# A change to a kernel

A Trainium2 kernel in Tile for eight cores. Each change is traced through the code before it is run; then its result is given, and at the end why.

## The inputs

From the reference program:

~~~python
kernel_name = 'mk_seq_preln_d1_jaxref_r4_2655cb'
~~~

The reference program's inputs, by name, type and shape, before any split over the cores:

~~~text
L0_attn_x: bfloat16 [8, 1024, 256]
L0_attn_W_dt: bfloat16 [256, 256]
L0_attn_b_dt: bfloat16 [256]
L0_attn_W_B: bfloat16 [8, 256]
L0_attn_W_C: bfloat16 [8, 256]
L0_attn_A_log: bfloat16 [256, 8]
L0_attn_D_param: bfloat16 [256]
L0_ffn_gate_w: bfloat16 [15, 256]
L0_ffn_fc1_w: bfloat16 [15, 512, 256]
L0_ffn_fc1_b: bfloat16 [15, 512]
L0_ffn_geglu_mult: bfloat16 [15, 256]
L0_ffn_fc2_w: bfloat16 [15, 256, 256]
L0_ffn_fc2_b: bfloat16 [15, 256]
L0_ffn_s_fc1_w: bfloat16 [1024, 256]
L0_ffn_s_fc1_b: bfloat16 [1024]
L0_ffn_s_geglu_mult: bfloat16 [512]
L0_ffn_s_fc2_w: bfloat16 [256, 512]
L0_ffn_s_fc2_b: bfloat16 [256]
~~~

## The kernel

This version passes the check below.

~~~python
import concourse.tile as tile
from concourse import mybir
from concourse import bass
from concourse.masks import make_identity, make_upper_triangular
from contextlib import ExitStack
AF = mybir.ActivationFunctionType
OP = mybir.AluOpType
F32 = mybir.dt.float32
BF = mybir.dt.bfloat16
AX = mybir.AxisListType
L, D, N, E, F, FS = 1024, 256, 8, 15, 256, 512
NT = L // 128
CH = [(0, 256), (256, 256), (512, 256), (768, 128), (896, 128)]
LD = [(0, 256), (256, 256), (512, 256), (768, 256)]
GRP = [0, 0, 1, 1]
CAP = [160, 128]
GTOK = [512, 384]
NCH = len(CH)
def input_shard_spec():
    return {"L0_attn_x": (("core_a", "core_b", "hbm"), None, None)}
def kernel(tc, ins, outs):
    nc = tc.nc
    out = outs[0]
    ins = {k: (v[:, :, :] if len(v.shape) == 3 else v[:, :] if len(v.shape) == 2 else v[:]) for k, v in ins.items()}
    x = ins["L0_attn_x"]
    with ExitStack() as es:
        cp = es.enter_context(tc.sbuf_pool(name="const", bufs=1))
        sm = es.enter_context(tc.sbuf_pool(name="small", bufs=4))
        rt = es.enter_context(tc.sbuf_pool(name="route", bufs=2))
        ps = es.enter_context(tc.psum_pool(name="psmm", bufs=4))
        pa = es.enter_context(tc.psum_pool(name="psacc", bufs=2))
        p2 = es.enter_context(tc.psum_pool(name="pssm", bufs=1))
        dr = es.enter_context(tc.tile_pool(name="dram", bufs=1, space=bass.MemoryType.DRAM))
        pl_ = es.enter_context(tc.psum_pool(name="pstl", bufs=1))
        wk = es.enter_context(tc.sbuf_pool(name="wk", bufs=2))
        nc.scalar.preload_act_table_set("softplus")
        xs = cp.tile([128, NT, D], BF, name="xs")
        for g in range(2):
            js = slice(g * 4, (g + 1) * 4)
            nc.sync.dma_start(out=xs[:, js], in_=x[0, g * 512:(g + 1) * 512].rearrange("(j p) d -> p j d", p=128))
        wbc = cp.tile([32, D], BF, name="wbc")
        wdt = cp.tile([128, 2, D], BF, name="wdt")
        ve = cp.tile([4, 128], BF, name="ve")
        alog = cp.tile([128, 2, N], BF, name="alog")
        nc.scalar.dma_start(out=wdt[:], in_=ins["L0_attn_W_dt"].rearrange("(h p) d -> p h d", p=128))
        nc.scalar.dma_start(out=wbc[0:8, :], in_=ins["L0_attn_W_B"])
        nc.scalar.dma_start(out=wbc[8:16, :], in_=ins["L0_attn_W_C"])
        nc.scalar.dma_start(out=wbc[16:31, :], in_=ins["L0_ffn_gate_w"])
        nc.scalar.dma_start(out=ve[0:2, :], in_=ins["L0_attn_b_dt"].rearrange("(h p) -> h p", p=128))
        nc.scalar.dma_start(out=ve[2:4, :], in_=ins["L0_attn_D_param"].rearrange("(h p) -> h p", p=128))
        nc.scalar.dma_start(out=alog[:], in_=ins["L0_attn_A_log"].rearrange("(h p) n -> p h n", p=128))
        ident = cp.tile([128, 128], BF, name="ident")
        make_identity(nc, ident[:])
        tri = cp.tile([128, 128], BF, name="tri")
        make_upper_triangular(nc, tri[:], val=1.0, diag=False)
        ones = cp.tile([128, 128], BF, name="ones")
        nc.gpsimd.memset(ones[:], 1.0)
        mhalf = cp.tile([128, NT], F32, name="mhalf")
        nc.gpsimd.memset(mhalf[:], -0.5)
        c_, r_ = (0.1 + 0.001) / 2, (0.1 - 0.001) / 2
        kt = 0.5 / (r_ + 1e-8)
        cb = cp.tile([128, 1], F32, name="cb")
        nc.gpsimd.memset(cb[:], -c_ * kt)
        ioE = cp.tile([128, E], F32, name="ioE")
        for e in range(E):
            nc.gpsimd.memset(ioE[:, e:e + 1], float(e))
        zt = cp.tile([128, 512], BF, name="zt")
        nc.gpsimd.memset(zt[:], 0.0)
        pwm = ps.tile([128, 512], F32, name="pwm", tag="mm")
        for i in range(14):
            nc.tensor.matmul(pwm[:], lhsT=zt[:, 0:128], rhs=zt[:], start=True, stop=True)
        mv = cp.tile([128, NT, 2], F32, name="mv")
        rstd = cp.tile([128, NT], F32, name="rstd")
        xln = rt.tile([128, NT, D], BF, name="xln", tag="xn", bufs=1)
        xlnT = cp.tile([128, 2, L], BF, name="xlnT")
        wdtT = cp.tile([128, 2, D], BF, name="wdtT")
        wbcT = cp.tile([128, 2, 32], BF, name="wbcT")
        bcT = cp.tile([16, L], BF, name="bcT")
        bcd = dr.tile([16, L], BF, name="bcd")
        dt = cp.tile([128, 2, L], F32, name="dt")
        vf = cp.tile([128, 4], F32, name="vf")
        pt = ps.tile([128, 4], BF, name="pv", tag="mm")
        nc.tensor.transpose(pt[:], ve[:], ident[0:4, 0:4])
        nc.vector.tensor_copy(vf[:], pt[:])
        pt = ps.tile([128, 2, D], BF, name="pt", tag="mm")
        for h in range(2):
            for g in range(2):
                nc.tensor.transpose(pt[:, h, g * 128:(g + 1) * 128], wdt[:, g, h * 128:(h + 1) * 128], ident[:])
        nc.scalar.copy(wdtT[:], pt[:])
        pt = ps.tile([128, 2, 32], BF, name="pt", tag="mm")
        for h in range(2):
            nc.tensor.transpose(pt[:, h, 0:31], wbc[0:31, h * 128:(h + 1) * 128], ident[0:31, 0:31])
        nc.scalar.copy(wbcT[:, :, 0:31], pt[:, :, 0:31])
        sp = None
        for g in range(2):
            js = slice(g * 4, (g + 1) * 4)
            sl = slice(g * 512, (g + 1) * 512)
            for j in range(g * 4, (g + 1) * 4):
                st = sm.tile([128, 6], F32, name="st")
                nc.vector.bn_stats(st[:], xs[:, j, :])
                nc.vector.bn_aggr(mv[:, j, :], st[:])
            nc.vector.tensor_scalar(out=rstd[:, js], in0=mv[:, js, 1], scalar1=1e-5, scalar2=None, op0=OP.add)
            nc.gpsimd.tensor_tensor(out=rstd[:, js], in0=rstd[:, js], in1=mhalf[:, js], op=OP.pow)
            for j in range(g * 4, (g + 1) * 4):
                nc.vector.tensor_scalar(out=xln[:, j, :], in0=xs[:, j, :], scalar1=mv[:, j, 0:1], scalar2=rstd[:, j:j + 1],
                                        op0=OP.subtract, op1=OP.mult)
            pt = ps.tile([128, 2, 512], BF, name="pt", tag="mm")
            for h in range(2):
                for jj in range(4):
                    nc.tensor.transpose(pt[:, h, jj * 128:(jj + 1) * 128], xln[:, g * 4 + jj, h * 128:(h + 1) * 128], ident[:])
            nc.vector.tensor_copy(xlnT[:, 0, sl], pt[:, 0])
            nc.scalar.copy(xlnT[:, 1, sl], pt[:, 1])
            pb = pa.tile([16, 512], F32, name="pb", tag="acc")
            for h in range(2):
                nc.tensor.matmul(pb[:], lhsT=wbcT[:, h, 0:16], rhs=xlnT[:, h, sl], start=h == 0, stop=h == 1)
            nc.vector.tensor_copy(bcT[:, sl], pb[:])
            nc.sync.dma_start(out=bcd[:, sl], in_=bcT[:, sl])
            for h in range(2):
                pz = ps.tile([128, 512], F32, name="pz", tag="mm")
                for k in range(2):
                    nc.tensor.matmul(pz[:], lhsT=wdtT[:, k, h * 128:(h + 1) * 128], rhs=xlnT[:, k, sl], start=k == 0, stop=k == 1)
                sp = nc.scalar.activation(out=dt[:, h, sl], in_=pz[:], func=AF.Softplus, bias=vf[:, h:h + 1])
        As = cp.tile([128, 2, N], F32, name="As")
        Ar = cp.tile([128, 2, N], F32, name="Ar")
        dtx = cp.tile([128, 2, L], BF, name="dtx")
        with tc.issue_after(sp.ins):
            nc.scalar.activation(out=As[:], in_=alog[:], func=AF.Tanh, scale=0.5 / (5.0 + 1e-8))
            nc.scalar.activation(out=As[:], in_=As[:], func=AF.Exp, scale=10.0)
            kA = -0.5 / (8.0 + 1e-8)
            nc.vector.tensor_scalar(out=Ar[:], in0=As[:], scalar1=kA, scalar2=None, op0=OP.mult)
            for g in range(2):
                sl = slice(g * 512, (g + 1) * 512)
                nc.scalar.activation(out=dt[:, :, sl], in_=dt[:, :, sl], func=AF.Tanh, scale=kt, bias=cb[:])
                nc.vector.tensor_scalar(out=dt[:, :, sl], in0=dt[:, :, sl], scalar1=r_ / 0.5, scalar2=c_, op0=OP.mult, op1=OP.add)
                nc.vector.tensor_tensor(out=dtx[:, :, sl], in0=dt[:, :, sl], in1=xlnT[:, :, sl], op=OP.mult)
        dgD = cp.tile([128, 2, 128], BF, name="dgD")
        for h in range(2):
            nc.gpsimd.tensor_scalar(out=dgD[:, h, :], in0=ident[:], scalar1=vf[:, 2 + h:3 + h], scalar2=None, op0=OP.mult)
        def load_bc(c):
            t0, TC = LD[c]
            sl = slice(t0, t0 + TC)
            BB = wk.tile([128, N, TC], BF, name="BB")
            CC = wk.tile([128, N, TC], BF, name="CC")
            nc.sync.dma_start(out=BB[:], in_=bcd[0:8, sl].partition_broadcast(128))
            i = nc.sync.dma_start(out=CC[:], in_=bcd[8:16, sl].partition_broadcast(128))
            return BB, CC, i
        bc = [load_bc(0), load_bc(1)]
        vl = cp.tile([102, 128], BF, name="vl")
        b2 = cp.tile([16, D], BF, name="b2")
        s1T = cp.tile([128, 2, 2 * FS], BF, name="s1T")
        s2T = cp.tile([128, 4, D], BF, name="s2T")
        w1T = cp.tile([128, E, 2, 2 * F], BF, name="w1T")
        w2T = cp.tile([128, E, 2, D], BF, name="w2T")
        xsds, ysds = [], []
        for g in range(2):
            xsds.append(dr.tile([E * CAP[g] + GTOK[g], D], BF, name=f"xsd{g}"))
            ysds.append(dr.tile([E * CAP[g] + GTOK[g], D], BF, name=f"ysd{g}"))
        def zero(g):
            rows = E * CAP[g] // 120 // 2
            return nc.sync.dma_start(out=xsds[g][0:E * CAP[g], :].rearrange("(p j r) d -> p j (r d)", p=120, r=2),
                                     in_=zt[0:120].unsqueeze(1).to_broadcast([120, rows, 512]))
        with tc.issue_after(bc[1][2].ins):
            nc.sync.dma_start(out=vl[0:60, :], in_=ins["L0_ffn_fc1_b"].rearrange("e (q p) -> (e q) p", p=128))
            nc.sync.dma_start(out=vl[60:90, :], in_=ins["L0_ffn_geglu_mult"].rearrange("e (q p) -> (e q) p", p=128))
            nc.sync.dma_start(out=vl[90:98, :], in_=ins["L0_ffn_s_fc1_b"].rearrange("(q p) -> q p", p=128))
            nc.sync.dma_start(out=vl[98:102, :], in_=ins["L0_ffn_s_geglu_mult"].rearrange("(q p) -> q p", p=128))
            nc.sync.dma_start(out=b2[0:15, :], in_=ins["L0_ffn_fc2_b"])
            nc.sync.dma_start(out=b2[15:16, :], in_=ins["L0_ffn_s_fc2_b"].rearrange("(a d) -> a d", a=1))
            zl = zero(0)
            nc.sync.dma_start_transpose(out=s1T[:], in_=ins["L0_ffn_s_fc1_w"])
            nc.sync.dma_start_transpose(out=s2T[:], in_=ins["L0_ffn_s_fc2_w"])
        def weights(e0, e1):
            for e in range(e0, e1):
                nc.sync.dma_start_transpose(out=w1T[:, e], in_=ins["L0_ffn_fc1_w"][e])
                i = nc.sync.dma_start_transpose(out=w2T[:, e], in_=ins["L0_ffn_fc2_w"][e])
            return i
        with tc.issue_after(zl.ins):
            wi = weights(0, 5)
        vlf = cp.tile([128, 102], F32, name="vlf")
        ptv = ps.tile([128, 102], BF, name="ptv", tag="mm")
        nc.tensor.transpose(ptv[:], vl[:], ident[0:102, 0:102])
        nc.vector.tensor_copy(vlf[:], ptv[:])
        x2 = cp.tile([128, NT, D], F32, name="x2")
        xn = rt.tile([128, NT, D], BF, name="xn", bufs=1)
        x2nT = cp.tile([128, 2, L], BF, name="x2nT")
        hprev = [None, None]
        mv2 = cp.tile([128, NT, 2], F32, name="mv2")
        rs2 = cp.tile([128, NT], F32, name="rs2")
        das, dbs, hhs, hcs, pys = {}, {}, {}, {}, {}
        def da(c, h):
            t0, TC = LD[c]
            sl = slice(t0, t0 + TC)
            d = wk.tile([128, N * TC], F32, name="da", bufs=4)
            v = d[:].rearrange("p (s n t) -> p s n t", s=2, n=N) if c == 3 else d[:].rearrange("p (s n t) -> p s n t", s=1, n=N)
            for n in range(N):
                nc.scalar.activation(out=v[:, :, n, :], in_=dt[:, h, sl].rearrange("p (s t) -> p s t", s=v.shape[1]), func=AF.Tanh, scale=Ar[:, h, n:n + 1])
            nc.scalar.activation(out=d[:], in_=d[:], func=AF.Exp, scale=8.0 / 0.5)
            das[c, h] = v
            if c == 3:
                das[4, h] = v[:, 1:2]
        def dbx(c, h):
            t0, TC = LD[c]
            sl = slice(t0, t0 + TC)
            d = wk.tile([128, N * TC], BF, name="db")
            if c == 3:
                v = d[:].rearrange("p (s n t) -> p s n t", s=2, n=N)
                for i in range(2):
                    nc.vector.tensor_tensor(out=v[:, i], in0=bc[c][0][:, :, i * 128:(i + 1) * 128],
                                            in1=dtx[:, h, t0 + i * 128:t0 + (i + 1) * 128].unsqueeze(1).to_broadcast([128, N, 128]), op=OP.mult)
                dbs[4, h] = v[:, 1:2]
            else:
                v = d[:].rearrange("p (s n t) -> p s n t", s=1, n=N)
                nc.vector.tensor_tensor(out=v[:, 0], in0=bc[c][0][:], in1=dtx[:, h, sl].unsqueeze(1).to_broadcast([128, N, TC]), op=OP.mult)
            dbs[c, h] = v
        def scan(c, h):
            TC = CH[c][1]
            a, b = das[c, h][:, 0], dbs[c, h][:, 0]
            if c > 0:
                t8 = sm.tile([128, N], F32, name="t8")
                nc.vector.tensor_tensor(out=t8[:], in0=a[:, :, 0], in1=hprev[h][:], op=OP.mult)
                nc.vector.tensor_tensor(out=b[:, :, 0], in0=b[:, :, 0], in1=t8[:], op=OP.add)
            nc.vector.memset(a[:, :, 0:1], 0.0)
            hh = wk.tile([128, N, TC], BF, name="hh", bufs=2)
            nc.vector.tensor_tensor_scan(out=hh[:].rearrange("p n t -> p (n t)"), data0=a.rearrange("p n t -> p (n t)"),
                                         data1=b.rearrange("p n t -> p (n t)"), initial=0.0, op0=OP.mult, op1=OP.add)
            if c < NCH - 1:
                hl = sm.tile([128, N], BF, name=f"hl{h}")
                nc.vector.tensor_copy(hl[:], hh[:, :, TC - 1])
                hprev[h] = hl
            hhs[c, h] = hh
        def hcm(c, h, eng):
            TC = CH[c][1]
            CC = bc[min(c, 3)][1]
            o = 128 if c == 4 else 0
            hc = wk.tile([128, N, TC], BF, name=f"hc{h}", bufs=1)
            eng.tensor_tensor(out=hc[:], in0=hhs[c, h][:], in1=CC[:, :, o:o + TC], op=OP.mult)
            hcs[c, h] = hc
        def ymm(c):
            t0, TC = CH[c]
            J, j0 = TC // 128, t0 // 128
            py = p2.tile([128, J, D], F32, name="py", tag="sm")
            for jj in range(J):
                j = j0 + jj
                for h in range(2):
                    o = py[:, jj, h * 128:(h + 1) * 128]
                    nc.tensor.matmul(o, lhsT=xlnT[:, h, j * 128:(j + 1) * 128], rhs=dgD[:, h, :], start=True, stop=False)
                    nc.tensor.matmul(o, lhsT=ident[:], rhs=xs[:, j, h * 128:(h + 1) * 128], start=False, stop=False)
                    for n in range(N):
                        nc.tensor.matmul(o, lhsT=hcs[c, h][:, n, jj * 128:(jj + 1) * 128], rhs=ident[:], start=False, stop=n == N - 1)
            nc.scalar.copy(x2[:, j0:j0 + J, :], py[:])
            pys[c] = py
        def bn(c):
            t0, TC = CH[c]
            J, j0 = TC // 128, t0 // 128
            for jj in range(J):
                st = sm.tile([128, 6], F32, name="st")
                nc.vector.bn_stats(st[:], pys[c][:, jj, :])
                nc.vector.bn_aggr(mv2[:, j0 + jj, :], st[:])
            js = slice(j0, j0 + J)
            nc.vector.tensor_scalar(out=rs2[:, js], in0=mv2[:, js, 1], scalar1=1e-5, scalar2=None, op0=OP.add)
            nc.gpsimd.tensor_tensor(out=rs2[:, js], in0=rs2[:, js], in1=mhalf[:, js], op=OP.pow)
        plrs = {}
        def norm(c):
            t0, TC = CH[c]
            J, j0 = TC // 128, t0 // 128
            for jj in range(J):
                j = j0 + jj
                nc.vector.tensor_scalar(out=xn[:, j, :], in0=pys[c][:, jj, :], scalar1=mv2[:, j, 0:1], scalar2=rs2[:, j:j + 1], op0=OP.subtract, op1=OP.mult)
            pt = ps.tile([128, 2, TC], BF, name="pt", tag="mm")
            for jj in range(J):
                for h in range(2):
                    nc.tensor.transpose(pt[:, h, jj * 128:(jj + 1) * 128], xn[:, j0 + jj, h * 128:(h + 1) * 128], ident[:])
            nc.scalar.copy(x2nT[:, :, t0:t0 + TC], pt[:])
            plr = p2.tile([128, 2, J, 16], F32, name="plr", tag="sm")
            plrs[c] = plr
            for jj in range(J):
                j = j0 + jj
                for h in range(2):
                    nc.tensor.matmul(plr[:, 0, jj, 0:E], lhsT=x2nT[:, h, j * 128:(j + 1) * 128], rhs=wbcT[:, h, 16:31], start=h == 0, stop=h == 1)
        mkb = cp.tile([128, NT, E], BF, name="mkb")
        RT = {}
        def route1(c):
            t0, TC = CH[c]
            J, j0 = TC // 128, t0 // 128
            dense = c == NCH - 1
            plr = plrs[c]
            lg = rt.tile([128, J, E], F32, name="lg")
            nc.vector.tensor_copy(lg[:], plr[:, 0, :, 0:E])
            m8 = rt.tile([128, J, 8], F32, name="m8")
            ix = rt.tile([128, J, 8], mybir.dt.uint32, name="ix")
            for jj in range(J):
                nc.vector.max(m8[:, jj, :], lg[:, jj, :])
                nc.vector.max_index(ix[:, jj, :], m8[:, jj, :], lg[:, jj, :])
            ixf = rt.tile([128, J, 3], F32, name="ixf")
            nc.vector.tensor_copy(ixf[:], ix[:, :, 0:3])
            M = rt.tile([128, J, 3, E], F32, name="M")
            sh4 = [128, J, 3, E]
            nc.vector.tensor_tensor(out=M[:], in0=ioE[:].unsqueeze(1).unsqueeze(1).to_broadcast(sh4),
                                    in1=ixf[:].unsqueeze(3).to_broadcast(sh4), op=OP.is_equal)
            mk = rt.tile([128, J, E], F32, name="mk")
            nc.vector.tensor_reduce(out=mk[:], in_=M[:].rearrange("p j k e -> p j e k"), axis=AX.X, op=OP.add)
            RT[c] = dict(lg=lg, m8=m8, M=M, mk=mk)
            if not dense:
                first = CH[GRP.index(GRP[c])][0] // 128
                nc.vector.tensor_copy(mkb[:, j0:j0 + J, :], mk[:])
                for jj in range(J):
                    j = j0 + jj
                    for i in range(first, j):
                        nc.tensor.matmul(plr[:, 1, jj, 0:E], lhsT=ones[:], rhs=mkb[:, i, :], start=i == first, stop=False)
                    nc.tensor.matmul(plr[:, 1, jj, 0:E], lhsT=tri[:], rhs=mkb[:, j, :], start=j == first, stop=True)
        def route2(c):
            t0, TC = CH[c]
            J, j0 = TC // 128, t0 // 128
            g = GRP[c]
            sh4 = [128, J, 3, E]
            sh3 = [128, J, E]
            rk = rt.tile([128, J, E], F32, name="rk")
            nc.vector.scalar_tensor_tensor(out=rk[:], in0=ioE[:].unsqueeze(1).to_broadcast(sh3), scalar=float(CAP[g]), in1=plrs[c][:, 1, :, 0:E], op0=OP.mult, op1=OP.add)
            t4 = rt.tile([128, J, 3, E], F32, name="t4")
            nc.vector.tensor_tensor(out=t4[:], in0=RT[c]["M"][:], in1=rk[:].unsqueeze(2).to_broadcast(sh4), op=OP.mult)
            posf = rt.tile([128, J, 3], F32, name="posf")
            nc.vector.tensor_reduce(out=posf[:], in_=t4[:], axis=AX.X, op=OP.add)
            posu = rt.tile([128, J * 3], mybir.dt.uint32, name="posu", bufs=4)
            nc.vector.tensor_copy(posu[:], posf[:].rearrange("p j k -> p (j k)"))
            RT[c]["posu"] = posu
        def scatter(c):
            t0, TC = CH[c]
            J, j0 = TC // 128, t0 // 128
            g = GRP[c]
            for jj in range(J):
                for k in range(3):
                    i = jj * 3 + k
                    sc = nc.gpsimd.indirect_dma_start(out=xsds[g][:, :], out_offset=bass.IndirectOffsetOnAxis(ap=RT[c]["posu"][:, i:i + 1], axis=0),
                                                      in_=xn[:, j0 + jj, :], in_offset=None).ins
                    tc.declare_no_dep(sc, group=f"sc{g}", reason="the scatters write distinct rows")
                    tc.add_to_no_dep_group(f"sc{g}", sc)
        def route3(c):
            t0, TC = CH[c]
            J, j0 = TC // 128, t0 // 128
            dense = c == NCH - 1
            lg, m8, M, mk = (RT[c][k] for k in ("lg", "m8", "M", "mk"))
            sh4 = [128, J, 3, E]
            sh3 = [128, J, E]
            df = rt.tile([128, J, E], F32, name="df")
            nc.vector.tensor_tensor(out=df[:], in0=lg[:], in1=m8[:, :, 0:1].to_broadcast(sh3), op=OP.subtract)
            ex = rt.tile([128, J, E], F32, name="ex")
            th = rt.tile([128, J, E], F32, name="th")
            nc.scalar.activation(out=th[:], in_=df[:], func=AF.Tanh, scale=0.5)
            dn = rt.tile([128, J, E], F32, name="dn")
            nc.vector.tensor_scalar(out=dn[:], in0=th[:], scalar1=-1.0, scalar2=1.0, op0=OP.mult, op1=OP.add)
            nc.vector.reciprocal(dn[:], dn[:])
            nc.vector.scalar_tensor_tensor(out=ex[:], in0=th[:], scalar=1.0, in1=dn[:], op0=OP.add, op1=OP.mult)
            z = rt.tile([128, J], F32, name="z")
            nc.vector.tensor_reduce(out=z[:], in_=ex[:], axis=AX.X, op=OP.add)
            nc.vector.tensor_tensor(out=ex[:], in0=ex[:], in1=mk[:], op=OP.mult)
            s3 = rt.tile([128, J], F32, name="s3")
            nc.vector.tensor_reduce(out=s3[:], in_=ex[:], axis=AX.X, op=OP.add)
            nc.vector.scalar_tensor_tensor(out=s3[:], in0=z[:], scalar=1e-20, in1=s3[:], op0=OP.mult, op1=OP.add)
            nc.vector.reciprocal(s3[:], s3[:])
            comb = rt.tile([128, J, 16], BF, name="comb")
            nc.vector.memset(comb[:, :, 15:16], 1.0)
            nc.vector.tensor_tensor(out=ex[:], in0=ex[:], in1=s3[:].unsqueeze(2).to_broadcast(sh3), op=OP.mult)
            nc.vector.tensor_copy(comb[:, :, 0:E], ex[:])
            w = ex
            if not dense:
                t5 = rt.tile([128, J, 3, E], F32, name="t5")
                nc.vector.tensor_tensor(out=t5[:], in0=M[:], in1=ex[:].unsqueeze(2).to_broadcast(sh4), op=OP.mult)
                w = rt.tile([128, J, 3], F32, name="w", bufs=4)
                nc.vector.tensor_reduce(out=w[:], in_=t5[:], axis=AX.X, op=OP.add)
            ptc = ps.tile([16, TC], BF, name="ptc", tag="mm")
            for jj in range(J):
                nc.tensor.transpose(ptc[:, jj * 128:(jj + 1) * 128], comb[:, jj, :], ident[:])
            cbT = rt.tile([16, TC], BF, name="cbT", bufs=4)
            nc.vector.tensor_copy(cbT[:], ptc[:])
            RT[c].update(w=w, cbT=cbT)
        def fold(e, eng):
            for q in range(2):
                m = vlf[:, 60 + 2 * e + q:61 + 2 * e + q]
                if eng is nc.scalar:
                    nc.scalar.activation(out=w2T[:, e, q, :], in_=w2T[:, e, q, :], func=AF.Copy, scale=m)
                else:
                    eng.tensor_scalar(out=w2T[:, e, q, :], in0=w2T[:, e, q, :], scalar1=m, scalar2=None, op0=OP.mult)
        def fold_s():
            for q in range(4):
                nc.vector.tensor_scalar(out=s2T[:, q, :], in0=s2T[:, q, :], scalar1=vlf[:, 98 + q:99 + q], scalar2=None, op0=OP.mult)
        def gate(a, ge, px, b, dve, xb):
            if dve:
                nc.vector.scalar_tensor_tensor(out=a, in0=px, scalar=b, in1=ge, op0=OP.add, op1=OP.mult)
            else:
                nc.scalar.activation(out=xb, in_=px, func=AF.Identity, bias=b)
        def shared(c, R, dve=True):
            t0, TC = CH[c]
            J, j0 = TC // 128, t0 // 128
            sl = slice(t0, t0 + TC)
            a = wk.tile([128, 4, TC], BF, name="as")
            for q2 in range(2):
                pg = ps.tile([128, 2, TC], F32, name="pg", tag="mm")
                px = ps.tile([128, 2, TC], F32, name="px", tag="mm")
                for i in range(2):
                    q = q2 * 2 + i
                    for k in range(2):
                        nc.tensor.matmul(pg[:, i, :], lhsT=s1T[:, k, FS + q * 128:FS + (q + 1) * 128], rhs=x2nT[:, k, sl], start=k == 0, stop=k == 1)
                for i in range(2):
                    q = q2 * 2 + i
                    for k in range(2):
                        nc.tensor.matmul(px[:, i, :], lhsT=s1T[:, k, q * 128:(q + 1) * 128], rhs=x2nT[:, k, sl], start=k == 0, stop=k == 1)
                ge = wk.tile([128, 2, TC], BF, name="ge")
                xb = wk.tile([128, 2, TC], BF, name="xb") if not dve else ge
                for i in range(2):
                    q = q2 * 2 + i
                    nc.scalar.activation(out=ge[:, i, :], in_=pg[:, i, :], func=AF.Gelu, bias=vlf[:, 94 + q:95 + q])
                    gate(a[:, q, :], ge[:, i, :], px[:, i, :], vlf[:, 90 + q:91 + q], dve, xb[:, i, :])
                if not dve:
                    nc.gpsimd.tensor_tensor(out=a[:, q2 * 2:q2 * 2 + 2, :], in0=ge[:], in1=xb[:], op=OP.mult)
            pc = pa.tile([128, J, D], F32, name="pc", tag="acc")
            for jj in range(J):
                nc.tensor.matmul(pc[:, jj, :], lhsT=R["cbT"][:, jj * 128:(jj + 1) * 128], rhs=b2[:], start=True, stop=False)
                for q in range(4):
                    nc.tensor.matmul(pc[:, jj, :], lhsT=a[:, q, jj * 128:(jj + 1) * 128], rhs=s2T[:, q, :], start=False, stop=q == 3)
            js = slice(j0, j0 + J)
            nc.vector.tensor_tensor(out=x2[:, js, :], in0=pc[:], in1=x2[:, js, :], op=OP.add)
        NE = [3, 5]
        def xload(g):
            ne = NE[g]
            for e0 in range(0, E, ne):
                xT = wk.tile([128, 2, ne * CAP[g]], BF, name=f"xT{g}", tag="xT", bufs=2)
                nc.sync.dma_start_transpose(out=xT[:], in_=xsds[g][e0 * CAP[g]:(e0 + ne) * CAP[g], :])
                yield xT
        def experts(g, xts):
            C = CAP[g]
            ne = NE[g]
            tail = C - 128
            for e0 in range(0, E, ne):
                xT = next(xts)
                ysb = wk.tile([128, ne, D], BF, name="ysb")
                if tail:
                    pt2 = pl_.tile([128, D], F32, name="pt2", tag="tl")
                for e in range(e0, e0 + ne):
                    o = (e - e0) * C
                    pg = ps.tile([128, 2, C], F32, name="pg", tag="mm")
                    px = ps.tile([128, 2, C], F32, name="px", tag="mm")
                    for q in range(2):
                        for k in range(2):
                            nc.tensor.matmul(pg[:, q, :], lhsT=w1T[:, e, k, F + q * 128:F + (q + 1) * 128], rhs=xT[:, k, o:o + C], start=k == 0, stop=k == 1)
                    for q in range(2):
                        for k in range(2):
                            nc.tensor.matmul(px[:, q, :], lhsT=w1T[:, e, k, q * 128:(q + 1) * 128], rhs=xT[:, k, o:o + C], start=k == 0, stop=k == 1)
                    ge = wk.tile([128, 2, C], BF, name="gee")
                    xb = wk.tile([128, 2, C], BF, name="xbe") if g == 0 else ge
                    a = wk.tile([128, 2, C], BF, name="ae")
                    for q in range(2):
                        nc.scalar.activation(out=ge[:, q, :], in_=pg[:, q, :], func=AF.Gelu, bias=vlf[:, 4 * e + 2 + q:4 * e + 3 + q])
                        gate(a[:, q, :], ge[:, q, :], px[:, q, :], vlf[:, 4 * e + q:4 * e + q + 1], g == 1, xb[:, q, :])
                    if g == 0:
                        nc.gpsimd.tensor_tensor(out=a[:], in0=ge[:], in1=xb[:], op=OP.mult)
                    py = pa.tile([128, D], F32, name="pyy", tag="acc")
                    for q in range(2):
                        nc.tensor.matmul(py[:], lhsT=a[:, q, 0:128], rhs=w2T[:, e, q, :], start=q == 0, stop=q == 1)
                    nc.scalar.copy(ysb[:, e - e0, :], py[:])
                    if tail:
                        i3 = e - e0
                        for q in range(2):
                            nc.tensor.matmul(pt2[i3 * 32:(i3 + 1) * 32, :], lhsT=a[:, q, 128:C], rhs=w2T[:, e, q, :], start=q == 0, stop=q == 1,
                                             tile_position=(0, i3 * 32))
                    if e < e0 + ne - 1:
                        yield
                nc.sync.dma_start(out=ysds[g][e0 * C:(e0 + ne) * C, :].rearrange("(e c) d -> c e d", c=C)[0:128], in_=ysb[:])
                if tail:
                    yst = wk.tile([96, D], BF, name="yst")
                    nc.vector.tensor_copy(yst[:], pt2[0:96, :])
                    for i in range(ne):
                        nc.sync.dma_start(out=ysds[g][(e0 + i) * C + 128:(e0 + i + 1) * C, :], in_=yst[i * 32:(i + 1) * 32, :])
                yield
        def dense_last(R):
            t0, TC = CH[NCH - 1]
            j = t0 // 128
            for e in range(E):
                pe = ps.tile([128, 4, 128], F32, name="pe", tag="mm")
                for q in (2, 3, 0, 1):
                    for k in range(2):
                        nc.tensor.matmul(pe[:, q, :], lhsT=w1T[:, e, k, q * 128:(q + 1) * 128], rhs=x2nT[:, k, t0:t0 + 128], start=k == 0, stop=k == 1)
                ge = wk.tile([128, 2, 128], BF, name="ged", bufs=2)
                a = wk.tile([128, 2, 128], BF, name="ad", bufs=2)
                for q in range(2):
                    nc.scalar.activation(out=ge[:, q, :], in_=pe[:, 2 + q, :], func=AF.Gelu, bias=vlf[:, 4 * e + 2 + q:4 * e + 3 + q])
                    nc.vector.scalar_tensor_tensor(out=a[:, q, :], in0=pe[:, q, :], scalar=vlf[:, 4 * e + q:4 * e + q + 1], in1=ge[:, q, :], op0=OP.add, op1=OP.mult)
                py = pa.tile([128, D], F32, name="pyd", tag="acc")
                for q in range(2):
                    nc.tensor.matmul(py[:], lhsT=a[:, q, :], rhs=w2T[:, e, q, :], start=q == 0, stop=q == 1)
                if e == E - 1:
                    fin = wk.tile([128, 1, D], BF, name="find")
                    o = fin[:, 0, :]
                else:
                    o = x2[:, j, :]
                nc.vector.scalar_tensor_tensor(out=o, in0=py[:], scalar=R["w"][:, 0, e:e + 1], in1=x2[:, j, :], op0=OP.mult, op1=OP.add)
            return fin
        def combine(c, R):
            g = GRP[c]
            t0, TC = CH[c]
            J, j0 = TC // 128, t0 // 128
            fin = wk.tile([128, J, D], BF, name="fin", bufs=4)
            for jj in range(J):
                j = j0 + jj
                for k in range(3):
                    gt = wk.tile([128, D], BF, name="gt", bufs=4)
                    ii = jj * 3 + k
                    nc.gpsimd.indirect_dma_start(out=gt[:], out_offset=None, in_=ysds[g][:, :],
                                                 in_offset=bass.IndirectOffsetOnAxis(ap=R["posu"][:, ii:ii + 1], axis=0))
                    o = fin[:, jj, :] if k == 2 else x2[:, j, :]
                    nc.vector.scalar_tensor_tensor(out=o, in0=gt[:], scalar=R["w"][:, jj, k:k + 1], in1=x2[:, j, :], op0=OP.mult, op1=OP.add)
            return fin
        def send(c, fin):
            t0, TC = CH[c]
            J = TC // 128
            every = wk.tile([128, 8, J, D], BF, name="every", tag="da", bufs=4)
            with tc.collective(replica_groups=[list(range(8))], shared_outs=[every[:]], sems=1) as cc:
                (recv,) = cc.sems
                inc = cc.remote_dma_broadcast_einops(every[:], fin[:], remote_sem=recv, repeat="R p j f -> S p R j f")
                cc.wait_inc(recv, inc, acquire=[every[:]])
            for i in range(2):
                if J == 2:
                    sel, rr, tt = every[:, :, i, :], slice(0, 8), t0 + i * 128
                else:
                    sel, rr, tt = every[:, i * 4:(i + 1) * 4, 0, :], slice(i * 4, (i + 1) * 4), t0
                (nc.sync, nc.scalar)[i].dma_start(out=out[rr, tt:tt + 128, :].rearrange("r p d -> p r d"), in_=sel)
        V, P, A = nc.vector, nc.gpsimd, nc.scalar
        ET = mybir.EngineType
        with tc.manual_schedule(engines={ET.DVE, ET.Activation, ET.Pool}):
            da(0, 0); dbx(0, 0); dbx(0, 1); da(0, 1)
            with tc.issue_after(wi.ins):
                bc.append(load_bc(2))
            with tc.issue_after(bc[2][2].ins):
                wi = weights(5, 11)
            scan(0, 0); hcm(0, 0, P); da(1, 0)
            scan(0, 1); hcm(0, 1, P); dbx(1, 0); da(1, 1)
            ymm(0)
            scan(1, 0)
            bn(0); hcm(1, 0, P); dbx(1, 1); da(2, 0)
            norm(0); fold_s()
            scan(1, 1); da(2, 1)
            fold(0, P)
            with tc.issue_after(wi.ins):
                bc.append(load_bc(3))
            with tc.issue_after(bc[3][2].ins):
                wi = weights(11, E)
            with tc.issue_after(wi.ins):
                zero(1)
            route1(0); hcm(1, 1, V); route2(0); ymm(1); dbx(2, 0); bn(1); scatter(0); dbx(2, 1)
            norm(1); route3(0); route1(1); route2(1); scatter(1)
            da(3, 0); scan(2, 0); hcm(2, 0, P); fold(1, P); fold(2, P); da(3, 1); route3(1)
            xts = xload(0)
            EA = experts(0, xts)
            shared(0, RT[0], False)
            scan(2, 1); hcm(2, 1, V); dbx(3, 0); dbx(3, 1); fold(3, A); fold(4, A); fold(5, A)
            shared(1, RT[1], False)
            next(EA); fold(6, A); ymm(2)
            scan(3, 0); next(EA); fold(7, A)
            hcm(3, 0, V); bn(2); next(EA); fold(8, A)
            norm(2); scan(3, 1); next(EA); fold(9, A); hcm(3, 1, V)
            route1(2); next(EA); fold(10, A); route2(2); ymm(3); scatter(2)
            scan(4, 0); next(EA); fold(11, A); bn(3)
            hcm(4, 0, V); norm(3); next(EA); fold(12, A)
            scan(4, 1); next(EA); fold(13, A); hcm(4, 1, V)
            route1(3); route2(3); ymm(4); scatter(3); next(EA); fold(14, A)
            bn(4); route3(2); norm(4); next(EA); route3(3); route1(4); route3(4)
            for _ in EA:
                pass
            xts = xload(1)
            shared(2, RT[2]); shared(3, RT[3])
            EB = experts(1, xts)
            for _ in EB:
                pass
            shared(4, RT[4])
            fins = [combine(c, RT[c]) for c in range(2)]
            find = dense_last(RT[4])
            fins += [combine(c, RT[c]) for c in range(2, 4)]
        for c in range(4):
            send(c, fins[c])
        send(4, find)
~~~

## The check

Each version is built for the chip and then run in the instruction-level simulator with its race detector on. The run must end, and the outputs must be finite and agree with the reference within bounds. A version can fail by a data race, a semaphore race, a deadlock, NaN or inf, wrong values, a read of memory that it has not written, or a refusal by the build. The simulator fills memory that was never written with NaN and refuses most reads of bytes that still belong to an earlier tile. Tile gives a tile its slot at its first write; tiles of one tag take their slots in the order in which the code first writes them, while other ready work may be reordered; a deadlock over slots is found when the kernel is built.

## Change 1, to the kernel above

~~~diff
--- before.py
+++ after.py
@@ -363,7 +363,7 @@
             nc.vector.tensor_copy(comb[:, :, 0:E], ex[:])
             w = ex
             if not dense:
-                t5 = rt.tile([128, J, 3, E], F32, name="t5")
+                t5 = rt.tile([128, J, 3, E], F32, name="t5", tag="t4")
                 nc.vector.tensor_tensor(out=t5[:], in0=M[:], in1=ex[:].unsqueeze(2).to_broadcast(sh4), op=OP.mult)
                 w = rt.tile([128, J, 3], F32, name="w", bufs=4)
                 nc.vector.tensor_reduce(out=w[:], in_=t5[:], axis=AX.X, op=OP.add)
@@ -388,11 +388,12 @@
                 nc.vector.scalar_tensor_tensor(out=a, in0=px, scalar=b, in1=ge, op0=OP.add, op1=OP.mult)
             else:
                 nc.scalar.activation(out=xb, in_=px, func=AF.Identity, bias=b)
-        def shared(c, R, dve=True):
-            t0, TC = CH[c]
-            J, j0 = TC // 128, t0 // 128
+        sha = {}
+        def shared1(c, dve):
+            t0, TC = CH[c]
             sl = slice(t0, t0 + TC)
             a = wk.tile([128, 4, TC], BF, name="as")
+            sha[c] = a
             for q2 in range(2):
                 pg = ps.tile([128, 2, TC], F32, name="pg", tag="mm")
                 px = ps.tile([128, 2, TC], F32, name="px", tag="mm")
@@ -412,6 +413,10 @@
                     gate(a[:, q, :], ge[:, i, :], px[:, i, :], vlf[:, 90 + q:91 + q], dve, xb[:, i, :])
                 if not dve:
                     nc.gpsimd.tensor_tensor(out=a[:, q2 * 2:q2 * 2 + 2, :], in0=ge[:], in1=xb[:], op=OP.mult)
+        def shared2(c, R):
+            t0, TC = CH[c]
+            J, j0 = TC // 128, t0 // 128
+            a = sha[c]
             pc = pa.tile([128, J, D], F32, name="pc", tag="acc")
             for jj in range(J):
                 nc.tensor.matmul(pc[:, jj, :], lhsT=R["cbT"][:, jj * 128:(jj + 1) * 128], rhs=b2[:], start=True, stop=False)
@@ -430,11 +435,30 @@
             C = CAP[g]
             ne = NE[g]
             tail = C - 128
+            st = {}
+            def second(e):
+                a, ysb, pt2 = st.pop(e)
+                i3 = e % ne
+                e0 = e - i3
+                py = pa.tile([128, D], F32, name="pyy", tag="acc")
+                for q in range(2):
+                    nc.tensor.matmul(py[:], lhsT=a[:, q, 0:128], rhs=w2T[:, e, q, :], start=q == 0, stop=q == 1)
+                nc.scalar.copy(ysb[:, i3, :], py[:])
+                if tail:
+                    for q in range(2):
+                        nc.tensor.matmul(pt2[i3 * 32:(i3 + 1) * 32, :], lhsT=a[:, q, 128:C], rhs=w2T[:, e, q, :], start=q == 0, stop=q == 1,
+                                         tile_position=(0, i3 * 32))
+                if i3 == ne - 1:
+                    nc.sync.dma_start(out=ysds[g][e0 * C:(e0 + ne) * C, :].rearrange("(e c) d -> c e d", c=C)[0:128], in_=ysb[:])
+                    if tail:
+                        yst = wk.tile([96, D], BF, name="yst")
+                        nc.vector.tensor_copy(yst[:], pt2[0:96, :])
+                        for i in range(ne):
+                            nc.sync.dma_start(out=ysds[g][(e0 + i) * C + 128:(e0 + i + 1) * C, :], in_=yst[i * 32:(i + 1) * 32, :])
             for e0 in range(0, E, ne):
                 xT = next(xts)
                 ysb = wk.tile([128, ne, D], BF, name="ysb")
-                if tail:
-                    pt2 = pl_.tile([128, D], F32, name="pt2", tag="tl")
+                pt2 = pl_.tile([128, D], F32, name="pt2", tag="tl") if tail else None
                 for e in range(e0, e0 + ne):
                     o = (e - e0) * C
                     pg = ps.tile([128, 2, C], F32, name="pg", tag="mm")
@@ -447,33 +471,30 @@
                             nc.tensor.matmul(px[:, q, :], lhsT=w1T[:, e, k, q * 128:(q + 1) * 128], rhs=xT[:, k, o:o + C], start=k == 0, stop=k == 1)
                     ge = wk.tile([128, 2, C], BF, name="gee")
                     xb = wk.tile([128, 2, C], BF, name="xbe") if g == 0 else ge
-                    a = wk.tile([128, 2, C], BF, name="ae")
+                    a = wk.tile([128, 2, C], BF, name="ae", bufs=2)
                     for q in range(2):
                         nc.scalar.activation(out=ge[:, q, :], in_=pg[:, q, :], func=AF.Gelu, bias=vlf[:, 4 * e + 2 + q:4 * e + 3 + q])
+                    for q in range(2):
                         gate(a[:, q, :], ge[:, q, :], px[:, q, :], vlf[:, 4 * e + q:4 * e + q + 1], g == 1, xb[:, q, :])
                     if g == 0:
                         nc.gpsimd.tensor_tensor(out=a[:], in0=ge[:], in1=xb[:], op=OP.mult)
-                    py = pa.tile([128, D], F32, name="pyy", tag="acc")
-                    for q in range(2):
-                        nc.tensor.matmul(py[:], lhsT=a[:, q, 0:128], rhs=w2T[:, e, q, :], start=q == 0, stop=q == 1)
-                    nc.scalar.copy(ysb[:, e - e0, :], py[:])
-                    if tail:
-                        i3 = e - e0
-                        for q in range(2):
-                            nc.tensor.matmul(pt2[i3 * 32:(i3 + 1) * 32, :], lhsT=a[:, q, 128:C], rhs=w2T[:, e, q, :], start=q == 0, stop=q == 1,
-                                             tile_position=(0, i3 * 32))
-                    if e < e0 + ne - 1:
-                        yield
-                nc.sync.dma_start(out=ysds[g][e0 * C:(e0 + ne) * C, :].rearrange("(e c) d -> c e d", c=C)[0:128], in_=ysb[:])
-                if tail:
-                    yst = wk.tile([96, D], BF, name="yst")
-                    nc.vector.tensor_copy(yst[:], pt2[0:96, :])
-                    for i in range(ne):
-                        nc.sync.dma_start(out=ysds[g][(e0 + i) * C + 128:(e0 + i + 1) * C, :], in_=yst[i * 32:(i + 1) * 32, :])
-                yield
+                    st[e] = (a, ysb, pt2)
+                    if e >= 1:
+                        second(e - 1)
+                    yield
+            second(E - 1)
         def dense_last(R):
             t0, TC = CH[NCH - 1]
             j = t0 // 128
+            st = {}
+            fin = wk.tile([128, 1, D], BF, name="find")
+            def second(e):
+                a = st.pop(e)
+                py = pa.tile([128, D], F32, name="pyd", tag="acc")
+                for q in range(2):
+                    nc.tensor.matmul(py[:], lhsT=a[:, q, :], rhs=w2T[:, e, q, :], start=q == 0, stop=q == 1)
+                o = fin[:, 0, :] if e == E - 1 else x2[:, j, :]
+                nc.vector.scalar_tensor_tensor(out=o, in0=py[:], scalar=R["w"][:, 0, e:e + 1], in1=x2[:, j, :], op0=OP.mult, op1=OP.add)
             for e in range(E):
                 pe = ps.tile([128, 4, 128], F32, name="pe", tag="mm")
                 for q in (2, 3, 0, 1):
@@ -484,16 +505,12 @@
                 for q in range(2):
                     nc.scalar.activation(out=ge[:, q, :], in_=pe[:, 2 + q, :], func=AF.Gelu, bias=vlf[:, 4 * e + 2 + q:4 * e + 3 + q])
                     nc.vector.scalar_tensor_tensor(out=a[:, q, :], in0=pe[:, q, :], scalar=vlf[:, 4 * e + q:4 * e + q + 1], in1=ge[:, q, :], op0=OP.add, op1=OP.mult)
-                py = pa.tile([128, D], F32, name="pyd", tag="acc")
-                for q in range(2):
-                    nc.tensor.matmul(py[:], lhsT=a[:, q, :], rhs=w2T[:, e, q, :], start=q == 0, stop=q == 1)
-                if e == E - 1:
-                    fin = wk.tile([128, 1, D], BF, name="find")
-                    o = fin[:, 0, :]
-                else:
-                    o = x2[:, j, :]
-                nc.vector.scalar_tensor_tensor(out=o, in0=py[:], scalar=R["w"][:, 0, e:e + 1], in1=x2[:, j, :], op0=OP.mult, op1=OP.add)
-            return fin
+                st[e] = a
+                if e >= 1:
+                    second(e - 1)
+                yield
+            second(E - 1)
+            yield fin
         def combine(c, R):
             g = GRP[c]
             t0, TC = CH[c]
@@ -533,46 +550,50 @@
                 wi = weights(5, 11)
             scan(0, 0); hcm(0, 0, P); da(1, 0)
             scan(0, 1); hcm(0, 1, P); dbx(1, 0); da(1, 1)
-            ymm(0)
-            scan(1, 0)
-            bn(0); hcm(1, 0, P); dbx(1, 1); da(2, 0)
+            scan(1, 0); dbx(1, 1); da(2, 0)
+            ymm(0); bn(0); hcm(1, 0, P)
+            scan(1, 1); da(2, 1)
             norm(0); fold_s()
-            scan(1, 1); da(2, 1)
-            fold(0, P)
             with tc.issue_after(wi.ins):
                 bc.append(load_bc(3))
             with tc.issue_after(bc[3][2].ins):
                 wi = weights(11, E)
             with tc.issue_after(wi.ins):
                 zero(1)
-            route1(0); hcm(1, 1, V); route2(0); ymm(1); dbx(2, 0); bn(1); scatter(0); dbx(2, 1)
-            norm(1); route3(0); route1(1); route2(1); scatter(1)
-            da(3, 0); scan(2, 0); hcm(2, 0, P); fold(1, P); fold(2, P); da(3, 1); route3(1)
+            hcm(1, 1, V); route1(0); dbx(2, 0); route2(0); ymm(1); bn(1); scatter(0); dbx(2, 1)
+            norm(1); route3(0); route1(1); da(3, 0); route2(1); scatter(1)
+            scan(2, 0); hcm(2, 0, P); da(3, 1); fold(0, A); fold(1, A); fold(2, A); route3(1)
             xts = xload(0)
             EA = experts(0, xts)
-            shared(0, RT[0], False)
+            shared1(0, False)
             scan(2, 1); hcm(2, 1, V); dbx(3, 0); dbx(3, 1); fold(3, A); fold(4, A); fold(5, A)
-            shared(1, RT[1], False)
-            next(EA); fold(6, A); ymm(2)
-            scan(3, 0); next(EA); fold(7, A)
-            hcm(3, 0, V); bn(2); next(EA); fold(8, A)
-            norm(2); scan(3, 1); next(EA); fold(9, A); hcm(3, 1, V)
-            route1(2); next(EA); fold(10, A); route2(2); ymm(3); scatter(2)
-            scan(4, 0); next(EA); fold(11, A); bn(3)
-            hcm(4, 0, V); norm(3); next(EA); fold(12, A)
-            scan(4, 1); next(EA); fold(13, A); hcm(4, 1, V)
-            route1(3); route2(3); ymm(4); scatter(3); next(EA); fold(14, A)
+            shared1(1, False)
+            next(EA); ymm(2); next(EA); fold(6, A)
+            scan(3, 0); hcm(3, 0, V); bn(2); next(EA); fold(7, A); next(EA)
+            norm(2); scan(3, 1); hcm(3, 1, V); next(EA); fold(8, A); fold(9, A)
+            route1(2); route2(2); ymm(3); scatter(2)
+            next(EA); fold(10, A); next(EA)
+            scan(4, 0); bn(3); hcm(4, 0, V); norm(3); next(EA); fold(11, A); next(EA)
+            scan(4, 1); hcm(4, 1, V); next(EA); fold(12, A); next(EA)
+            route1(3); route2(3); ymm(4); scatter(3); fold(13, A); fold(14, A)
             bn(4); route3(2); norm(4); next(EA); route3(3); route1(4); route3(4)
             for _ in EA:
                 pass
+            shared2(0, RT[0]); shared2(1, RT[1])
             xts = xload(1)
-            shared(2, RT[2]); shared(3, RT[3])
+            shared1(2, True); shared1(3, True)
             EB = experts(1, xts)
+            next(EB); next(EB)
+            shared2(2, RT[2]); shared2(3, RT[3])
             for _ in EB:
                 pass
-            shared(4, RT[4])
+            shared1(4, True)
             fins = [combine(c, RT[c]) for c in range(2)]
-            find = dense_last(RT[4])
+            DL = dense_last(RT[4])
+            next(DL)
+            shared2(4, RT[4])
+            for find in DL:
+                pass
             fins += [combine(c, RT[c]) for c in range(2, 4)]
         for c in range(4):
             send(c, fins[c])
~~~

### Trace

1. Hunks in order.
- `t5` takes `tag="t4"` in pool `rt` (2 slots).
- `shared` splits into `shared1` (writes `a`, tag "as", kept in `sha[c]`) and `shared2` (reads `cbT`, `b2`, `sha[c]`, `s2T`; writes `pc`, tag "acc"; adds into `x2`).
- `experts` gains `st` and `second(e)`, which runs one expert late. It touches `pyy` ("acc", 2 slots), `pt2` ("tl", 1 slot), `ysb`, `yst`, and "ae" with `bufs=2`.
- The gelu and gate loops of `experts` are separated.
- `dense_last` becomes a generator with the same lag.
- The schedule moves `ymm`, `bn`, `hcm`, `norm` and the folds. `shared2(0)` and `shared2(1)` now stand after the EA loop, and later groups interleave with EB and DL.

2. `t5` under "t4". Can two live tiles of this tag block each other? `t4` is written in `route2` and read at once by `nc.vector.tensor_reduce(out=posf[:], in_=t4[:]...)`. `t5` is written in `route3` and read by the reduce into `w`. Each tile has one reader, next in line on the same engine, and the shapes are equal per J. Two slots always come free.

3. "as" tiles. `wk` gives 2 slots. `a(0)` and `a(1)` stay live across all of EA, and the next first write is in `shared1(2, True)`, after `shared2(0, RT[0]); shared2(1, RT[1])`. `shared1(4)` follows `shared2(2)`. The slot order of this tag is satisfiable.

4. Moved front part. "da" has 4 slots: `da(2, 0)` reuses the slot of (0,0), read by `scan(0, 0)`, earlier; `da(2, 1)` follows `scan(0, 1)`; `da(3, 0)` follows `scan(1, 0)`. "hh" has 2: `scan(1, 0)` needs `hcm(0, 0, P)`, earlier, and `scan(2, 0)` needs `hcm(1, 0, P)`, earlier. "db": `dbx(1, 1)` follows `scan(0, 1)`. "hc0" has 1: `hcm(1, 0, P)` needs `ymm(0)`, which now precedes it. "sm" has 1: py0, plr0 (`norm(0)`), then py1 in `ymm(1)`, after `route2(0)` read plr0. No cycle in these.

5. The folds. Is `w2T` folded before `second(e)` reads it? `fold(0, A)` to `fold(5, A)` precede the first `next(EA)`. The second `next` runs `second(0)`. `fold(11, A)` is coded after the 8th `next`, while `second(11)` comes at the 13th; `fold(14, A)` precedes the 12th. All folds come before their readers.

6. What stays alive longer because `shared2` moved? It reads `R["cbT"]`. The tile is `cbT = rt.tile([16, TC], BF, name="cbT", bufs=4)`. `route3` runs for c = 0, 1, 2, 3, 4, which makes five tiles on four slots. The fifth first write is `nc.vector.tensor_copy(cbT[:], ptc[:])` in `route3(4)`, and it needs cbT(0) released. The only readers of cbT(0) are the matmuls of `shared2(0, RT[0])`, coded after `route3(4)` and after `for _ in EA`. Before the change `shared(0, ...)` came well before `route3(4)`.

7. Can those matmuls run before the copy all the same? The manual schedule covers `engines={ET.DVE, ET.Activation, ET.Pool}`; TensorE is not in it, so its ready work may be reordered. The operands `sha[0]`, `b2` and `s2T` are ready. The output `pc` is a tile of tag "acc" in `pa`, and its first write comes, in code order, after every `pyy` of EA, up to `pyy(14)`. So `shared2(0)` cannot start before `second(14)` has first written its tile.

8. How far has EA got at `route3(4)`? The `next(EA)` calls count: 2 on the `ymm(2)` line, 2 after `scan(3, 0)`, 1 after `scan(3, 1)`, 2 around `fold(10, A)`, 2 after `scan(4, 0)`, 2 after `scan(4, 1)`, 1 after `norm(4)`. That is 12. Call k does expert k-1's first half and `second(k-2)`. So experts 0 to 11 have first halves, and seconds 0 to 10 are coded. `second(11)`, experts 12 to 14 and `second(12)` to `second(14)` are coded after `route3(4)`.

9. Does anything in that remainder need VectorE? Group 0 gates use ScalarE (`AF.Identity`) and the product is on `nc.gpsimd`. But `second(11)` has i3 = 11 % 3 = 2 = ne - 1, so it does `nc.vector.tensor_copy(yst[:], pt2[0:96, :])` for group e0 = 9. In VectorE's manual order this copy stands behind the cbT(4) copy. With VectorE's order fixed, a blocked copy holds up all behind it.

10. Following the consequence. `pt2` has one slot (`pstl`, bufs=1). The tile for e0 = 12 is first written by the tail matmul of `second(12)`, which needs the e0 = 9 tile released by that yst copy. Hence the tail matmul of expert 12 waits for it.

11. Does `pyy(14)` depend on that tail matmul? "ae" has `bufs=2`. a(12) is read by the py matmuls and by `lhsT=a[:, q, 128:C]`, the tail. a(14) needs the slot of a(12) or of a(13), and the tail of 13 writes the same `pt2` tile as the tail of 12. So the GpSimd product writing a(14) waits for the tail of 12, and `pyy(14)`, whose lhsT is a(14), waits for a(14).

12. The cycle closes:
- the cbT(4) copy on VectorE waits for `shared2(0)`'s matmuls;
- they wait for the "acc" turn after `pyy(14)`;
- `pyy(14)` waits for a(14), which waits for the tail of `second(12)`;
- that tail waits for the `pt2` slot, and so for the yst copy of e0 = 9;
- the yst copy stands behind the cbT(4) copy on VectorE.

Freedom on TensorE does not break it, since every edge is a slot, a data dependency, a tag order or the fixed VectorE order.

13. Could an earlier release help? `pt2` for e0 = 6 is copied in `second(8)`, at call 10, before `route3(4)`, so the e0 = 9 tile is placed but not drained. `posu` and `w` have four tiles each on `bufs=4` (dense makes none), so neither adds slack nor another cycle.

14. Remaining places. In group 1 `tail` is 0 and `pt2` is None, so `second` skips it; `i3 = e % ne` matches e - e0 since e0 is a multiple of ne. In `dense_last`, "ad" has 2 slots and `second(e - 1)` frees one before e + 1. `find` is bound to `fin` by the last yield. `shared2(4)` adds into `x2` between expert steps, and the sum is order-free. Nothing there fails sooner.

15. Weighing: the slot cycle of steps 6 to 12 holds on every schedule that keeps VectorE's manual order, and it should be met while slots are being assigned in the build, before any data is computed. No competing race or wrong value was found. The forecast is a deadlock over the fifth `cbT`.

Verdict before the run: it deadlocks (chance of passing: 4 in 100).

### Result

The version deadlocked.

~~~text
concourse.bass_interp.DeadlockException: Deadlock detected!
Tile cbT_1569 (needed by I-1570, InstTensorCopy from kernel.py::374) is waiting for a slot of tag 'cbT' (without tag= or offset=, a tile's tag is its name) of pool 'route' (bufs=4); all of that tag's slots are held by cbT_1473, cbT_1533, cbT_691, cbT_804.
Tile pt2_1574 (needed by I-1627, InstMatmult from kernel.py::449) is waiting for a slot of tag 'tl' of pool 'pstl' (bufs=1); all of that tag's slots are held by pt2_1325.
Tile ae_1641 (needed by I-1646, InstTensorTensor from kernel.py::480) is waiting for a slot of tag 'ae' (without tag= or offset=, a tile's tag is its name) of pool 'wk' (bufs=2); all of that tag's slots are held by ae_1587, ae_1617.
Tile xT1_1973 (needed by I-1974, InstDmaTransposeAnt from kernel.py::432) is waiting for a slot of tag 'xT' of pool 'wk' (bufs=2); all of that tag's slots are held by xT1_1751, xT1_1869.
Tile px_1706 (needed by I-1711, InstMatmult from kernel.py::407) is waiting for a slot of tag 'mm' of pool 'psmm' (bufs=4); all of that tag's slots are held by pg_1690, pg_1705, ptc_1567, px_1691.
If the tiles on a line above must be live at the same time, raise bufs= for their tag or give some of them another tag.
Core 0, ins I-1601, InstTensorCopy from kernel.py::455 deadlocked waiting for instruction I-1570, InstTensorCopy from kernel.py::374 to start in instruction I-1601
Core 0, ins I-1602, InstDMACopy from kernel.py::457 deadlocked waiting for instruction I-1601, InstTensorCopy from kernel.py::455 to complete in instruction I-1602
Core 0, ins I-1603, InstDMACopy from kernel.py::457 deadlocked waiting for instruction I-1601, InstTensorCopy from kernel.py::455 to complete in instruction I-1603
Core 0, ins I-1628, InstMatmult from kernel.py::449 deadlocked waiting for instruction I-1627, InstMatmult from kernel.py::449 to start in instruction I-1628
[cut]
~~~

## Trying a fix

Steps 6 to 12 found this cycle: the message has cbT_1569 (I-1570) short of four slots, pt2_1574 behind pt2_1325, and copy I-1601 behind I-1570. A repair can let `route3(4)` write while cbT(0) lives; a fifth slot does so and keeps the late `shared2`.

~~~diff
--- before.py
+++ after.py
@@ -371,5 +371,5 @@
             for jj in range(J):
                 nc.tensor.transpose(ptc[:, jj * 128:(jj + 1) * 128], comb[:, jj, :], ident[:])
-            cbT = rt.tile([16, TC], BF, name="cbT", bufs=4)
+            cbT = rt.tile([16, TC], BF, name="cbT", bufs=5)
             nc.vector.tensor_copy(cbT[:], ptc[:])
             RT[c].update(w=w, cbT=cbT)
~~~

Five `cbT` tiles on five slots never wait for a release, so the VectorE copy runs, the yst copy follows and `pt2` drains. A slot is 256 bf16, 512 bytes per partition; sharing tag "t4" already gave back two slots of 384 bytes, so the space total stays below the passing kernel's. The risk is a second cycle that the first hid in the EB or `dense_last` interleaving; the orders of "acc", "as", "mm" and "ae" there look satisfiable. Chance of passing: 90 in 100.

The patched version passed the check.

The run confirms that a fifth `cbT` slot breaks the cycle, and that no second deadlock, race or wrong value was hidden behind it; the patched version was not run on a chip. The patch cures the fault for the check. It adds no order and gives up 512 bytes per partition, while all of the change stays. Coding `shared2(0, RT[0])` before `route3(4)` would be another place to mend; no run tested it.

## Why change 1 failed

The deciding rule is the stated one, that tiles of one tag are first written in code order, joined to the slot counts in the code and the fixed VectorE order: here the slots of cbT(0), `pt2` and a(12) come free only after each tile's last reader. Before the change `shared(0, RT[0], False)` stood ahead of the experts, so the first `cbT` was read and its `pc` written before any `pyy`, and the fifth `cbT` found a free slot.

On a chip. The build stops while the instructions are being ordered, so no program exists and nothing reaches a chip.

The trace in hindsight. Steps 6 to 12 decided it, and the message shows the VectorE, `pt2` and `ae` waits of them. The "acc" edge of step 7 rests on the stated first-write order; the printed part of the message has no "acc" line. The recount of 12 `next(EA)` calls before `route3(4)` holds, with seconds 0 to 10 coded. The result settles step 13's question: no earlier release helped. The patched version passed with only the `cbT` count raised, which bears out the finding of steps 4 and 14 that the other tags bring no cycle of their own.

To carry over. When a consumer is split off and moved later, count, for every tag it reads, the tiles first written from the one it reads up to its new place, that one included, and compare with `bufs`. If one lacks a slot, follow the blocked write's engine order and the consumer's own output tag for a way back.
